# A change to a kernel

A Trainium2 kernel in raw Bass. Each change is traced through the code before it is run; then its result is given, and at the end why.

## The inputs

From the reference program:

~~~python
kernel_name = 'mk_metaformer_d2_conv_nchw128_r4_c515b0'
~~~

The reference program's inputs, by name, type and shape:

~~~text
x: float32 [4, 32, 28, 28]
L0_conv_w_shift1: float32 [32, 32, 1, 1]
L0_conv_w_add1: float32 [32, 32, 1, 1]
L0_conv_bn1_gamma: float32 [32]
L0_conv_bn1_beta: float32 [32]
L0_conv_bn1_mean: float32 [32]
L0_conv_bn1_var: float32 [32]
L0_conv_w_shift2: float32 [32, 32, 3, 3]
L0_conv_w_add2: float32 [32, 32, 3, 3]
L0_conv_bn2_gamma: float32 [32]
L0_conv_bn2_beta: float32 [32]
L0_conv_bn2_mean: float32 [32]
L0_conv_bn2_var: float32 [32]
L0_ffn_ffn_w1: float32 [33, 19, 32, 128]
L0_ffn_ffn_b1: float32 [33, 19, 128]
L0_ffn_ffn_w2: float32 [33, 19, 128, 32]
L0_ffn_ffn_b2: float32 [33, 19, 32]
L0_ffn_wq: float32 [33, 19, 32, 32]
L0_ffn_wk: float32 [33, 19, 32, 32]
L0_ffn_wv: float32 [33, 19, 32, 32]
L0_ffn_wo: float32 [33, 19, 32, 32]
L0_ffn_attn_mask: bool [33, 19]
L0_ffn_ffn_mask: bool [33, 19]
L1_conv_w1: float32 [32, 32, 3, 3]
L1_conv_b1: float32 [32]
L1_conv_w2: float32 [32, 32, 3, 3]
L1_conv_b2: float32 [32]
L1_conv_s_in: float32 [1]
L1_conv_s_a1: float32 [1]
L1_conv_s_a2: float32 [1]
L1_ffn_sigma: float32 [16]
L1_ffn_phi: float32 [1024, 16]
L1_ffn_M_u: float32 [4, 3, 32, 32]
L1_ffn_M_phi_plus: float32 [4, 16, 32, 32]
L1_ffn_M_phi_minus: float32 [4, 16, 32, 32]
L1_ffn_log_weights: float32 [4]
L1_ffn_gumbel: float32 [4]
~~~

## The kernel

This version passes the check below. Parts that the changes do not touch are left out, as marked.

~~~python
from contextlib import ExitStack, contextmanager
import concourse.bass as bass
from concourse import mybir
F32 = mybir.dt.float32
BF16 = mybir.dt.bfloat16
I32 = mybir.dt.int32
U32 = mybir.dt.uint32
U8 = mybir.dt.uint8
ALU = mybir.AluOpType
ACT = mybir.ActivationFunctionType
AX = mybir.AxisListType
ds = bass.ds
P = 128
NIMG, C, SIDE = 4, 32, 28
T = SIDE * SIDE
QU = T // 4
HT = T // 2
HROWS = SIDE // 2
PS_ = SIDE + 2
PADF = 904
NB, NOPS, HID = 33, 19, 128
STEPS = (3, 4, 3)
WARM = dict(inputs=6, means=4, deviations=4, choice=8, weights=8, exponentials=2, sums=2, copies=10)
SHORT = 7
OPW = 1024
QT, NQ = 112, 7
NK = 16
NPH = T // 2
QC, Q0 = (4 * QT, 3 * QT), (0, 4 * QT)
PR = 4
ADDS = (5, 4)
ADDED = (0, 5, 9)
LE, LO = NPH + 127, NPH + 128
MAGIC = 12582912.0
SCALE = float(C) ** -0.5
SEGS = [(0, 49, 3), (49, 98, 2), (98, 196, 1), (196, 392, 0)]
PC = dict(g=0, be=2, mu=4, va=6, cb=8, sc=10, lw=13, gu=17, sg=21, n=25)
# ... lines 38 to 44 left out
def on_scalar(c8, cg=0):
    return c8 in (1, 4, 6)
RG = 5
CQ = 8
NG = CQ + 9 * CQ
ON_ACT = [on_scalar(g % CQ) for g in range(NG)]
ACT_UPTO = [sum(ON_ACT[:g]) for g in range(NG + 1)]
DVE_UPTO = [g - a for g, a in enumerate(ACT_UPTO)]
# ... lines 53 to 66 left out
def build(nc, x, par, con, ws1, wa1c, wa1r, ws2, wa2c, wa2r, amt, fmt, fwa, fwb, aw,
          cw1, cw2, phe, pho, mpp, mpm, mu, out):
    with ExitStack() as ctx:
        def sb(name, shape, dt=F32):
            return ctx.enter_context(nc.sbuf_tensor(name, shape, dt))
        def sem(name):
            return ctx.enter_context(nc.semaphore(name))
        PS = ctx.enter_context(nc.psum_tensor("PS", [P, 8, 512], F32))
        X = sb("X", [P, T]); XN = sb("XN", [P, T])
        TMP = sb("TMP", [P, NIMG * PS_ * PS_])
        XC, SQ, SD, RS = (TMP[:, n * T:n * T + T] for n in range(4))
        SDC = sb("SDC", [P, QU]); RSC = sb("RSC", [P, QU]); Y1 = sb("Y1", [P, T])
        H1P = sb("H1P", [P, PADF]); S2P = sb("S2P", [P, PADF])
        Y2R = TMP[:, :].rearrange("p (b t) -> p b t", b=NIMG)
        X1 = sb("X1", [P, T]); HSUM = sb("H", [P, PS_ * SIDE]); H = HSUM[:, 0:T]
        pool_ = sb("pool_", [P, 2 * NQ * T + NK * (NPH + 1)])
        RING = pool_[:, 0:RG * NIMG * T].rearrange("p (n b t) -> p n b t", n=RG, b=NIMG)
        arena = pool_[:, 0:2 * NQ * T]
        HO = pool_[:, 2 * NQ * T:].rearrange("p (k t) -> p k t", k=NK)
        HIDT = arena[:, 0:4 * T].rearrange("p (n t) -> p n t", n=8)
        UEV = arena[:, 0:4 * T].rearrange("p (n t) -> p n t", n=8)
        HE = sb("HE", [P, NK, NPH])
        QZ = sb("QZ", [P, 4, T])
        Y1R = QZ
        PAR = sb("PAR", [P, PC["n"]]); CON = sb("CON", [P, CC["n"]])
# ... lines 92 to 94 left out
        BN = sb("BN", [P, 24])
        AMT = sb("AMT", [P, NOPS * NB], U8); FMT = sb("FMT", [P, NOPS * NB], U8)
        AMF = HSUM[:, 0:NOPS * NB]; KEYT = sb("KEYT", [P, NOPS * NB])
        LOOK = sb("LOOK", [P, NOPS * NB]); NEXT = sb("NEXT", [P, NOPS]); CAND = sb("CAND", [P, NOPS]); MX8 = sb("MX8", [P, 8])
        KMAX = sb("KMAX", [P, 1]); PREV = sb("PREV", [P, 1])
        KINT = sb("KINT", [P, 1], I32); PINT = sb("PINT", [P, 1], I32)
# ... lines 101 to 104 left out
        VT = sb("VT", [P, NIMG, NQ * C])
        TOPS = sb("TOPS", [P, 2 * NQ, NIMG]); REST = sb("REST", [P, NQ, NIMG])
        MB = sb("MB", [P, NQ, P], BF16); MROW = sb("MROW", [P, T], BF16)
        IDB = sb("IDB", [P, QT], BF16); MINUS = sb("MINUS", [P, QT], BF16)
        XS9 = Y1
        UT = WS2[:, 0:8, :]
        KEYS = Y1; QT_ = QZ[:, 0, :]
        NUM = RS; DEN = SD
        PT = arena[:, 0:PR * NIMG * QC[0]].rearrange("p (n b t) -> p n b t", n=PR, b=NIMG)
        ACC = arena[:, PR * NIMG * QC[0]:(PR + 1) * NIMG * QC[0]].rearrange("p (b t) -> p b t", b=NIMG)
        CW1 = sb("CW1", [P, 9 * P]); CW2 = sb("CW2", [P, 9 * P])
        CQ1 = sb("CQ1", [P, 9 * P], BF16); CQ2 = sb("CQ2", [P, 9 * P], BF16)
        XQP = H1P[:, 0:PADF // 2].bitcast(BF16); HQP = H1P[:, PADF // 2:PADF].bitcast(BF16)
        WS1N = CQ2[:, 0:2 * C].bitcast(F32)
        WS2N = CQ1[:, 0:9 * 2 * C].bitcast(F32).rearrange("p (k m) -> p k m", k=9)
        NMG = sb("NMG", [P, 1])
        WMX = sb("WMX", [P, 2]); WRW = sb("WRW", [P, 2]); QS = sb("QS", [P, 24])
        MPP = sb("MPP", [P, 4, P]); MPM = sb("MPM", [P, 4, P]); MSC = sb("MSC", [P, 4, P])
        ASEG = sb("ASEG", [P, 2, 4, P]); MUR = sb("MUR", [P, 4, 96]); MUS = sb("MUS", [P, 4, 96])
        MUL = sb("MUL", [P, 4, C]); ULAG = QZ
        WSM = sb("WSM", [P, 48]); WIX = sb("WIX", [P, 8], U32)
        UPZ = CW1[:, 0:2 + 1024]
        URV = CW2[:, 0:1024]
        def con_(name, w=None, rows=P):
            a = CC[name]
            return CON[0:rows, a:a + (w or P)]
        def par_(name, i=0, w=1):
            return PAR[:, PC[name] + i:PC[name] + i + w]
        def half(ap, h):
            return ap[:, h * HT:(h + 1) * HT]
        def quarter(ap, q):
            return ap[:, q * QU:(q + 1) * QU]
        def rows(ap, h, dh=0, dw=0):
            v = ap[:, 0:PS_ * PS_].rearrange("p (a b) -> p a b", a=PS_)
            return v[:, h * HROWS + dh:h * HROWS + dh + HROWS, dw:dw + SIDE]
        def bank(b, w=HT, rows_=slice(0, P)):
            return PS[rows_, b, 0:w]
        def window(tap):
            v = Y2R.rearrange("p b (r c) -> p b r c", r=PS_)
            return v[:, :, tap // 3:tap // 3 + SIDE, tap % 3:tap % 3 + SIDE]
        def inner(b0, h, n=2):
            v = Y2R.rearrange("p b (r c) -> p b r c", r=PS_)
            return v[:, b0:b0 + n, 1 + h * HROWS:1 + h * HROWS + HROWS, 1:1 + SIDE]
        def grid(ap):
            return ap.rearrange("p (a b) -> p a b", b=SIDE)
        SEL = {True: con_("sel1", 256).rearrange("p (c m) -> p c m", c=CQ),
               False: con_("sel2", 256).rearrange("p (c m) -> p c m", c=CQ)}
        def by_image(src, n, c0=0, w=None):
            return [(slice(32 * b, 32 * b + 32), bass.AP(src.tensor, c0 + 8 * n * b, [[32 * n, 4], [n, 8], [1, w or n]])) for b in range(NIMG)]
        s = {n: sem(n) for n in (
            "sp_woke idle_src corr_in ws_rep x_low_in x_in par_in con_in wa1_in w_a_in sum_in mask_in ws2_in cw_in strip_in mst_in "
            "ln_mean ln_cent ln_sq ln_var ln_sd ln_rs ln_bc ln_out con_mean con_head "
            "bn_sd bn_ready bn_chain pads zeroed c1_done y1_ready ring_free dve_unit act_unit adder_done "
            "h1_ready c2_done y2_ready s2_done s2_ready xs9_ready xs9_chain h2_ready x1_tmp x1_ready "
            "key_chain key_ready row_done decided "
            "ffn_wa ffn_wb att_w ffn_h1 hid_act hid_dve ffn_out ffn_h bias_kept att_proj keys_done q_done v_proj v_done "
            "sc_done st_done top_step top_split top_rows row_act row_dve exp_done acc_done den_done pv_done num_out den_out att_scaled att_wo att_h "
            "wmx_part wmx_rows wmx_row wmx_bc q_sc q_chain cq_chain cq_done x2_ready q_xin cc_done cv_relu cv_q x3_ready "
            "wexp w_fill w_soft u_mixed w_chain sg_ready d_chain d_ready lags_in ut_done ut_ready urv_ready u_done uev_act uev_dve mix_done y_ready stored"
        ).split()}
        ctx.enter_context(nc.allow_non_contiguous_dma("weights' rows are short"))
        block = ctx.enter_context(nc.Block())
        @block.sync
        def _(sp):
            sp.dma_start(half(X, 0), half(x, 0)).then_inc(s["x_in"], 16)
            for q, rows_ in by_image(par, PC["n"], 0, PC["cb"]):
                sp.dma_start(PAR[q, 0:PC["cb"]], rows_).then_inc(s["par_in"], 16)
            sp.dma_start(PAR[:, PC["cb"]:], par[:, PC["cb"]:]).then_inc(s["par_in"], 16)
            sp.dma_start(WS1N, bass.AP(ws1.tensor, 0, [[C * P + C, NIMG], [P, C], [1, C]])).then_inc(s["wa1_in"], 16)
            sp.dma_start(WA1[:, :], bass.AP(wa1c.tensor, 0, [[CQ, 4], [C, C], [1, CQ]])).then_inc(s["wa1_in"], 16)
            for b in range(NIMG):
                for g in range(4):
                    sp.dma_start(WS2N[32 * b + 8 * g:32 * b + 8 * g + 8, :, :],
                                 bass.AP(ws2.tensor, (32 * g + 8 * b) * 9 * P + C * b, [[9 * P, 8], [P, 9], [1, C]])).then_inc(s["ws2_in"], 16)
            for q, rows_ in by_image(con, CC["n"], CC["dmask"], 1):
                sp.dma_start(DMK[q, :], rows_).then_inc(s["sum_in"], 16)
            for q, rows_ in by_image(wa1r, C):
                sp.dma_start(WA1R[q, :], rows_).then_inc(s["sum_in"], 16)
            for q, rows_ in by_image(wa2r, 9 * C):
                sp.dma_start(WA2R[q, :], rows_).then_inc(s["sum_in"], 16)
            for q in range(4):
                sp.dma_start(WA2[32 * q:32 * q + 32, :], bass.AP(wa2c.tensor, CQ * q, [[9 * C, C], [C, 9], [1, CQ]])).then_inc(s["w_a_in"], 16)
            sp.dma_start(AMT[0:1, :], amt).then_inc(s["mask_in"], 16)
            sp.dma_start(FMT[0:1, :], fmt).then_inc(s["mask_in"], 16)
            sp.dma_start(HE[:, :, :], bass.AP(phe.tensor, 0, [[1, P], [LE, NK], [1, NPH]])).then_inc(s["strip_in"], 16)
            sp.wait_ge(s["adder_done"], 2)
            sp.dma_start(HO[:, :, :], bass.AP(pho.tensor, 0, [[1, P], [LO, NK], [1, NPH + 1]])).then_inc(s["strip_in"], 16)
            code = sp.alloc_register("sp_code"); which = sp.alloc_register("sp_which")
            raw = sp.alloc_register("sp_raw")
            chosen = sp.alloc_register("sp_chosen")
            def fetch():
                sp.load(raw, KINT[0:1, 0:1], bass_reorder=False)
                sp.reg_mov(code, sp.snap(raw) & (OPW - 1))
                c = sp.snap(code, min_val=0, max_val=4 * NB + 7)
                op = NOPS - (sp.snap(raw, min_val=0, max_val=(NOPS + 1) * OPW - 1) >> OPW.bit_length() - 1)
                sp.reg_mov(which, (NB - (c >> 2)) * NOPS + op)
                w = sp.snap(which, min_val=0, max_val=NB * NOPS - 1)
                with sp.If((c & 1) > 0):
                    sp.dma_start(W4R[:, :, :].rearrange("p i m -> p (i m)"),
                                 aw[ds(w, 1), :, :].broadcast_to([NIMG, C, 4 * C])).then_inc(s["att_w"], 16)
                    sp.nop()
                with sp.If((c & 2) > 0):
                    sp.dma_start(W1R[:, :],
                                 fwa[ds(w, 1), :, :].broadcast_to([NIMG, C, HID + 1])).then_inc(s["ffn_wa"], 16)
                    sp.dma_start(W2S[:, :], fwb[ds(w, 1), :, :].rearrange("a h d -> (a h) d")).then_inc(s["ffn_wb"], 16)
                    sp.nop()
            sp.wait_ge(s["decided"], 1)
            fetch()
            sp.reg_mov(chosen, 1)
            with active_steps(sp, code):
                n = sp.snap(chosen, min_val=1, max_val=NB)
                sp.wait_ge(s["decided"], n + 1)
                sp.sem_inc(s["sp_woke"], 1)
                sp.reg_add(chosen, chosen, 1)
                fetch()
            sp.wait_ge(s["ln_out"], 8)
            for b in range(NIMG):
                for lag in range(3):
                    sp.dma_start(ULAG[32 * lag:32 * lag + 32, b, :], UPZ[32 * b:32 * b + 32, 2 - lag:2 - lag + T]).then_inc(s["lags_in"], 16)
            sp.wait_ge(s["y_ready"], 2)
            sp.dma_start(out, Y1[:, :]).then_inc(s["stored"], 16)
            sp.wait_ge(s["stored"], 16)
        @block.gpsimd
        def _(g):
            hd = CC["head"]
            g.dma_start(CON[:, 0:QU], con[:, 0:QU]).then_inc(s["con_mean"], 16)
            g.dma_start(CON[:, QU:hd], con[:, QU:hd]).then_inc(s["con_head"], 16)
            g.dma_start(CON[:, hd:], con[:, hd:]).then_inc(s["con_in"], 16)
            g.memset(H1P[:, :], 0.0).then_inc(s["pads"], 1)
            g.memset(S2P[:, :], 0.0).then_inc(s["pads"], 1)
            g.wait_ge(s["wa1_in"], 32)
            g.tensor_copy(WS1[:, :].rearrange("p (n m) -> p n m", n=4),
                          WS1N.unsqueeze(1).to_broadcast([P, 4, C])).then_inc(s["ws_rep"], 1)
            g.wait_ge(s["con_in"], 16)
            g.tensor_copy(CORRN[0:C, :].rearrange("p (a c) -> p a c", a=4),
                          con_("corr").rearrange("p (a b c) -> p a b c", a=4, b=NIMG)[0:C, :, 0, :]).then_inc(s["corr_in"], 1)
            g.dma_start(MPP[:, :, :], mpp).then_inc(s["mst_in"], 16)
            g.dma_start(MPM[:, :, :], mpm).then_inc(s["mst_in"], 16)
            for b in range(NIMG):
                g.dma_start(MUR[32 * b:32 * b + 32, :, :], mu).then_inc(s["mst_in"], 16)
            g.dma_start(CW1[:, :], cw1).then_inc(s["cw_in"], 16)
            g.dma_start(CW2[:, :], cw2).then_inc(s["cw_in"], 16)
            g.wait_ge(s["ws2_in"], 256)
            for tap in range(9):
                g.tensor_copy(WS2[:, tap, :].rearrange("p (n m) -> p n m", n=4),
                              WS2N[:, tap, :].unsqueeze(1).to_broadcast([P, 4, C])).then_inc(s["ws_rep"], 1)
            g.memset(MB[:, :, :], 0.0).then_inc(s["zeroed"], 1)
            g.memset(B2C[:, :], 0.0).then_inc(s["ffn_h"], 1)
            g.memset(MINUS[:, :], -1.0).then_inc(s["zeroed"], 1)
            g.tensor_copy(IDB[:, :], con_("ident", QT)).then_inc(s["zeroed"], 1)
            g.wait_ge(s["ln_out"], 2)
            edge = Y2R.rearrange("p b (r c) -> p b r c", r=PS_)
            for e in (edge[:, :, 0, :], edge[:, :, PS_ - 1, :], edge[:, :, 1:1 + SIDE, 0], edge[:, :, 1:1 + SIDE, PS_ - 1]):
                g.memset(e, 0.0).then_inc(s["pads"], 1)
            g.wait_ge(s["adder_done"], 2)
            g.memset(H1P[:, :], 0.0).then_inc(s["pads"], 1)
            g.wait_ge(s["cq_done"], 2)
            g.memset(UPZ, 0.0).then_inc(s["zeroed"], 1)
            g.memset(URV, 0.0).then_inc(s["zeroed"], 1)
        @block.scalar
        def _(a):
            def norm(k, eps):
                for h in range(2):
                    a.wait_ge(s["ln_cent"], 2 * k + h + 1)
                    a.activation(half(SQ, h), half(XC, h), ACT.Square).then_inc(s["ln_sq"], 1)
                a.wait_ge(s["ln_var"], k + 1)
                a.activation(SDC[:, :], bank(2, QU), ACT.Sqrt, bias=con_(eps, 1)).then_inc(s["ln_sd"], 1)
            a.dma_start(half(X, 1), half(x, 1)).then_inc(s["x_low_in"], 16)
            a.wait_ge(s["con_head"], 16)
            a.activation(WSM[:, 44:45], con_("eps6", 1), ACT.Sqrt)
            norm(0, "eps6")
            a.wait_ge(s["par_in"], 80)
            a.activation(BN[:, 0:2], par_("va", 0, 2), ACT.Sqrt, bias=con_("eps5", 1)).then_inc(s["bn_sd"], 1)
            a.activation(WSM[:, 36:40], par_("sg", 0, 4), ACT.Sqrt).then_inc(s["sg_ready"], 1)
            a.wait_ge(s["sg_ready"], 1)
            a.activation(WSM[:, 40:44], WSM[:, 36:40], ACT.Sqrt).then_inc(s["sg_ready"], 1)
# ... lines 281 to 283 left out
            for h in range(2):
                a.wait_ge(s["c1_done"], h + 1)
                a.activation(Y1R[:, 0:2, h * HT:h * HT + HT], PS[:, 4 - 4 * h:6 - 4 * h, 0:HT], ACT.Copy).then_inc(s["y1_ready"], 1)
            a.wait_ge(s["y1_ready"], 4)
            a.wait_ge(s["wa1_in"], 32)
            for g in range(CQ):
                if ON_ACT[g]:
                    if g >= RG:
                        a.wait_ge(s["ring_free"], g - RG + 1)
                    a.activation(RING[:, g % RG, :, :], Y1R[:, :, :], ACT.Abs, bias=WA1[:, g:g + 1],
                                 scale=-1.0).then_inc(s["act_unit"], 1)
            a.wait_ge(s["adder_done"], 1)
            a.wait_ge(s["bn_ready"], 1)
            a.wait_ge(s["pads"], 1)
            for h in range(2):
                a.activation(rows(H1P, h, 1, 1), grid(bank(6 + h)), ACT.Relu, bias=BN[:, 10:11],
                             scale=BN[:, 8:9]).then_inc(s["h1_ready"], 1)
            a.wait_ge(s["pads"], 6)
            a.wait_ge(s["c2_done"], 1)
            for c in range(2):
# ... lines 304 to 348 left out
                    def sums_out(ch):
                        a.wait_ge(s["pv_done"], k * 14 + (NQ * ch + NQ))
                        a.activation(NUM[:, Q0[ch]:Q0[ch] + QC[ch]], bank(6, QC[ch]), ACT.Copy).then_inc(s["num_out"], 1)
# ... lines 352 to 409 left out
        def _(v):
            nln = 0
            nb = 1
            def bl(ins):
                nonlocal nb
                nb += 1
                ins.then_inc(s["bn_chain"], 1)
                v.wait_ge(s["bn_chain"], nb)
            def batch_norms():
                v.wait_ge(s["sum_in"], 16 * 12)
                v.tensor_reduce(BN[:, 2:3], WA1R[:, :], AX.X, ALU.add)
                bl(v.tensor_reduce(BN[:, 3:4], WA2R[:, :], AX.X, ALU.add))
                v.wait_ge(s["bn_sd"], 1)
                bl(v.reciprocal(BN[:, 4:6], BN[:, 0:2]))
                bl(v.tensor_tensor(BN[:, 6:8], BN[:, 4:6], par_("g", 0, 2), ALU.mult))
                v.tensor_scalar(BN[:, 8:10], BN[:, 6:8], -1.0, None, ALU.mult)
                v.wait_ge(s["con_in"], 16)
                bl(v.scalar_tensor_tensor(BN[:, 12:14], BN[:, 2:4], DMK[:, 0:1], par_("mu", 0, 2), ALU.mult, ALU.subtract))
                bl(v.tensor_tensor(BN[:, 14:16], BN[:, 12:14], BN[:, 6:8], ALU.mult))
                v.tensor_tensor(BN[:, 10:12], BN[:, 14:16], par_("be", 0, 2), ALU.add).then_inc(s["bn_ready"], 1)
            def norm(k, src, dst, between=None):
                for h in range(2):
                    v.wait_ge(s["ln_mean"], 2 * k + h + 1)
                    v.tensor_tensor(half(XC, h), half(src, h), bank(h), ALU.subtract).then_inc(s["ln_cent"], 1)
                if between:
                    between()
                v.wait_ge(s["ln_sd"], k + 1)
                v.reciprocal(RSC[:, :], SDC[:, :]).then_inc(s["ln_rs"], 1)
                for h in range(2):
                    v.wait_ge(s["ln_bc"], 2 * k + h + 1)
                    v.tensor_tensor(dst(h), half(XC, h), bank(h), ALU.mult).then_inc(s["ln_out"], 1)
            nw = 0
            def wl(ins):
                nonlocal nw
                nw += 1
                ins.then_inc(s["w_chain"], 1)
                v.wait_ge(s["w_chain"], nw)
            def gates():
                v.wait_ge(s["par_in"], 80)
                wl(v.tensor_tensor(WSM[:, 0:4], par_("lw", 0, 4), par_("gu", 0, 4), ALU.add))
                v.tensor_reduce(WSM[:, 13:14], WSM[:, 0:4], AX.X, ALU.max).then_inc(s["bn_chain"], 1)
                v.wait_ge(s["bn_chain"], 1)
                wl(v.tensor_scalar(WSM[:, 4:8], WSM[:, 0:4], WSM[:, 13:14], None, ALU.subtract))
            v.memset(XC[:, 0:QU], 0.0).then_inc(s["idle_src"], 1)
            v.memset(NMG[:, :], -MAGIC)
            v.memset(WSM[:, 16:24], -1.0).then_inc(s["w_fill"], 1)
            v.wait_ge(s["x_in"], 16)
            v.wait_ge(s["x_low_in"], 16)
            norm(0, X, lambda h: half(XN, h), gates)
            for h in range(2):
                v.wait_ge(s["c1_done"], h + 1)
                v.tensor_copy(Y1R[:, 2:4, h * HT:h * HT + HT], PS[:, 6 - 4 * h:8 - 4 * h, 0:HT]).then_inc(s["y1_ready"], 1)
            v.wait_ge(s["y1_ready"], 4)
            v.wait_ge(s["wa1_in"], 32)
            for g in range(CQ):
                if not ON_ACT[g]:
                    if g >= RG:
                        v.wait_ge(s["ring_free"], g - RG + 1)
                    v.tensor_scalar(RING[:, g % RG, :, :], Y1R[:, :, :], WA1[:, g:g + 1], None,
                                    ALU.max).then_inc(s["dve_unit"], 1)
            batch_norms()
            v.wait_ge(s["cw_in"], 32)
            v.tensor_reduce(WMX[:, 0:1], CW1[:, :], AX.X, ALU.max, apply_absolute_value=True).then_inc(s["wmx_part"], 1)
            v.tensor_reduce(WMX[:, 1:2], CW2[:, :], AX.X, ALU.max, apply_absolute_value=True).then_inc(s["wmx_part"], 1)
            b4 = con_("blk4", NB, 1).unsqueeze(1).to_broadcast([1, NOPS, NB])
            kt = KEYT[0:1, :].rearrange("p (o b) -> p o b", o=NOPS)
            lk = LOOK[0:1, :].rearrange("p (o b) -> p o b", o=NOPS)
            def look_ahead():
                v.tensor_tensor(lk, b4, PREV[0:1, :].unsqueeze(2).to_broadcast([1, NOPS, NB]), ALU.is_lt)
                v.drain()
                v.tensor_tensor(lk, lk, kt, ALU.mult)
                v.drain()
                v.tensor_reduce(NEXT[0:1, :], lk, AX.X, ALU.max)
                v.drain()
                v.tensor_tensor(NEXT[0:1, :], NEXT[0:1, :], con_("opw", NOPS, 1), ALU.add)
                v.drain()
            def past():
                v.tensor_single_scalar(PINT[0:1, :], KINT[0:1, :], OPW - 4, ALU.bitwise_and)
                v.drain()
                v.tensor_copy(PREV[0:1, :], PINT[0:1, :])
                v.drain()
# ... lines 491 to 502 left out
            def ql(ins):
                nonlocal nq
                nq += 1
                ins.then_inc(s["q_chain"], 1)
                v.wait_ge(s["q_chain"], nq)
            def widest():
                v.wait_ge(s["wmx_rows"], 1)
                v.tensor_reduce(WRW[0:1, :], PS[0:1, 0, 0:256].rearrange("p (a b) -> p a b", a=2), AX.X, ALU.max).then_inc(s["wmx_row"], 1)
            def scales():
                v.wait_ge(s["wmx_bc"], 1)
                ql(v.tensor_scalar(QS[:, 0:2], PS[:, 1, 0:2], 1.0 / 127.0, None, ALU.mult))
                v.reciprocal(QS[:, 2:4], QS[:, 0:2]).then_inc(s["q_sc"], 1)
                ql(v.reciprocal(QS[:, 4:7], par_("sc", 0, 3)))
                ql(v.tensor_tensor(QS[:, 8:10], QS[:, 0:2], par_("sc", 0, 2), ALU.mult))
                ql(v.reciprocal(QS[:, 12:14], QS[:, 8:10]))
                ql(v.tensor_tensor(QS[:, 14:16], par_("cb", 0, 2), QS[:, 12:14], ALU.mult))
# ... lines 519 to 521 left out
            def box(step):
                if step == 0:
                    v.wait_ge(s["s2_ready"], 2)
                    v.tensor_tensor(hs, y2[:, :, 0:SIDE], y2[:, :, 1:1 + SIDE], ALU.add).then_inc(s["xs9_chain"], 1)
                else:
                    v.wait_ge(s["xs9_chain"], step)
                if step == 1:
                    v.tensor_tensor(hs, hs, y2[:, :, 2:2 + SIDE], ALU.add).then_inc(s["xs9_chain"], 1)
                if step == 2:
                    v.tensor_tensor(xs, hs[:, 0:SIDE, :], hs[:, 1:1 + SIDE, :], ALU.add).then_inc(s["xs9_chain"], 1)
                if step == 3:
                    v.tensor_tensor(xs, xs, hs[:, 2:2 + SIDE, :], ALU.add).then_inc(s["xs9_ready"], 1)
            nd = 0
            def dl(ins):
                nonlocal nd
                nd += 1
                ins.then_inc(s["d_chain"], 1)
            def mixers(par_i, step):
                v.wait_ge(s["d_chain"], nd)
                if step == 0:
                    v.wait_ge(s["mst_in"], 16 * 6)
                    dl(v.tensor_tensor(MSC[:, :, :], MPP[:, :, :], MPM[:, :, :], (ALU.add, ALU.subtract)[par_i]))
                if step == 1:
                    v.wait_ge(s["sg_ready"], 2)
                    for i in range(4):
                        m = MSC[:, i, :].rearrange("p (g e) -> p g e", g=4)
                        dl(v.tensor_tensor(m, m, WSM[:, 40:44].unsqueeze(2).to_broadcast([P, 4, C]), ALU.mult))
                if step == 2:
                    dl(v.tensor_scalar(ASEG[:, par_i, 0, :], MSC[:, 0, :], WSM[:, 24:25], None, ALU.mult))
                if step > 2:
                    i = step - 2
                    dl(v.scalar_tensor_tensor(ASEG[:, par_i, i, :], MSC[:, i, :], WSM[:, 24 + i:25 + i], ASEG[:, par_i, i - 1, :],
                                              ALU.mult, ALU.add))
            def u_mixers(i):
                v.wait_ge(s["u_mixed"], i)
                if i == 0:
                    v.tensor_scalar(MUS[:, 0, :], MUR[:, 0, :], WSM[:, 24:25], None, ALU.mult).then_inc(s["u_mixed"], 1)
                else:
                    v.scalar_tensor_tensor(MUS[:, i, :], MUR[:, i, :], WSM[:, 24 + i:25 + i], MUS[:, i - 1, :],
                                           ALU.mult, ALU.add).then_inc(s["u_mixed"], 1)
            def quantised(i, step):
                src = (CW1, CW2)[i]
                if step == 0:
                    v.wait_ge(s["q_sc"], 1)
                    v.tensor_scalar(src[:, :], src[:, :], QS[:, 2 + i:3 + i], -128.0, ALU.mult, ALU.max).then_inc(s["cq_chain"], 1)
                if step == 1:
                    v.wait_ge(s["cq_chain"], 2 * i + 1)
                    v.tensor_scalar(src[:, :], src[:, :], 127.0, MAGIC, ALU.min, ALU.add).then_inc(s["cq_chain"], 1)
            def biases():
                ql(v.tensor_scalar(QS[:, 14:16], QS[:, 14:16], -2.0 ** 31, 2.0 ** 31, ALU.max, ALU.min))
                ql(v.tensor_scalar(QS[:, 16:18], QS[:, 14:16], MAGIC, -MAGIC, ALU.add, ALU.add))
                ql(v.tensor_tensor(QS[:, 18:20], QS[:, 14:16], QS[:, 14:16], ALU.mult))
                ql(v.tensor_scalar(QS[:, 18:20], QS[:, 18:20], 2.0 ** 44, None, ALU.is_lt))
                ql(v.tensor_tensor(QS[:, 16:18], QS[:, 16:18], QS[:, 14:16], ALU.subtract))
                ql(v.tensor_tensor(QS[:, 16:18], QS[:, 16:18], QS[:, 18:20], ALU.mult))
                ql(v.tensor_tensor(QS[:, 16:18], QS[:, 16:18], QS[:, 14:16], ALU.add))
                ql(v.tensor_tensor(QS[:, 10:12], QS[:, 16:18], QS[:, 8:10], ALU.mult))
            v.wait_ge(s["mask_in"], 32)
            nk = 0
            def kl(ins):
                nonlocal nk
                nk += 1
                ins.then_inc(s["key_chain"], 1)
                v.wait_ge(s["key_chain"], nk)
            for step in range(6):
                mixers(0, step)
            for i in range(4):
                u_mixers(i)
            v.wait_ge(s["pads"], 6)
            v.wait_ge(s["c2_done"], 1)
            for c in range(2):
                v.tensor_copy(inner(0, 1, 4)[64 * c:64 * c + 64],
                              PS[64:128, 0:4, 0:HT].rearrange("p b (r c) -> p b r c", r=HROWS)).then_inc(s["y2_ready"], 1)
            v.wait_ge(s["y2_ready"], 4)
            v.wait_ge(s["w_a_in"], 64)
            for n in range(9 * CQ):
# ... lines 598 to 609 left out
                    kl(v.tensor_copy(KEYT[0:1, :], FMT[0:1, :]))
                if n in (22, 24, 28, 30, 34, 36):
                    mixers(1, (22, 24, 28, 30, 34, 36).index(n))
                if n in (50, 52):
                    quantised(0, (n - 50) // 2)
                if n in (54, 56):
                    quantised(1, (n - 54) // 2)
                if not ON_ACT[g]:
                    v.wait_ge(s["ring_free"], g - RG + 1)
                    v.tensor_scalar(RING[:, g % RG, :, :].rearrange("p b (r c) -> p b r c", r=SIDE), window(n // CQ),
                                    WA2[:, n:n + 1], None, ALU.max).then_inc(s["dve_unit"], 1)
            kl(v.scalar_tensor_tensor(KEYT[0:1, :], KEYT[0:1, :], 2.0, AMF[0:1, :], ALU.mult, ALU.add))
            kl(v.tensor_scalar(AMF[0:1, :], KEYT[0:1, :], 0.0, None, ALU.is_gt))
            af = AMF[0:1, :].rearrange("p (o b) -> p o b", o=NOPS)
            kl(v.tensor_tensor(af, af, b4, ALU.mult))
            v.tensor_tensor(kt, kt, af, ALU.add).then_inc(s["key_ready"], 1)
            v.memset(PREV[0:1, :], 1e6).then_inc(s["key_ready"], 1)
            v.wait_ge(s["key_ready"], 2)
# ... lines 628 to 635 left out
            def decide(count):
                v.wait_ge(s["row_done"], count)
                row = PS[0:1, 6, 0:NOPS]
                v.tensor_reduce(KMAX[0:1, :], row, AX.X, ALU.max)
                v.drain()
                v.scalar_tensor_tensor(CAND[0:1, :], row, KMAX[0:1, :], NEXT[0:1, :], ALU.is_equal, ALU.mult)
                v.drain()
                v.tensor_reduce(KMAX[0:1, :], CAND[0:1, :], AX.X, ALU.max)
                v.drain()
                v.tensor_copy(KINT[0:1, :], KMAX[0:1, :]).then_inc(s["decided"], 1)
                v.drain()
            def residual():
                v.tensor_tensor(X[:, :], X1[:, :], H[:, :], ALU.add).then_inc(s["x2_ready"], 1)
# ... lines 649 to 668 left out
                        v.tensor_reduce(TOPS[0:QT, u, :], PS[0:QT, 4 - 4 * (u % 2):8 - 4 * (u % 2), 0:HT], AX.X, ALU.max).then_inc(s["top_step"], 1)
# ... lines 670 to 682 left out
                    def added(ch, i):
                        st, w = NQ * ch + i, QC[ch]
                        v.wait_ge(s["exp_done"], k * 28 + (2 * st + 2))
                        if i > 1:
                            v.wait_ge(s["acc_done"], k * ADDED[2] + (ADDED[ch] + i - 1))
                        v.tensor_tensor(ACC[0:QT, :, 0:w], PT[0:QT, (st - 1) % PR, :, 0:w] if i == 1 else ACC[0:QT, :, 0:w],
                                        PT[0:QT, st % PR, :, 0:w], ALU.add).then_inc(s["acc_done"], 1)
# ... lines 690 to 723 left out
            norm(2, X, lambda h: half(XN, h))
            def hold(src, recip, low, high, tmp):
                ql(v.tensor_scalar(tmp, src, recip, low, ALU.mult, ALU.max))
                ql(v.tensor_scalar(tmp, tmp, high, MAGIC, ALU.min, ALU.add))
            v.wait_ge(s["pads"], 7)
            for h in range(2):
                v.wait_ge(s["ln_out"], 4 + h + 1)
                hold(half(XN, h), QS[:, 4:5], -128.0, 127.0, half(SD, h))
                v.tensor_scalar(rows(XQP, h, 1, 1), grid(half(SD, h)), -MAGIC, None, ALU.add).then_inc(s["q_xin"], 1)
            for h in range(2):
                v.wait_ge(s["cv_relu"], h + 1)
                hold(half(SQ, h), QS[:, 5:6], 0.0, 255.0, half(XC, h))
                v.tensor_scalar(rows(HQP, h, 1, 1), grid(half(XC, h)), -MAGIC, None, ALU.add).then_inc(s["cv_q"], 1)
            for h in range(2):
                v.wait_ge(s["cv_relu"], 2 + h + 1)
                hold(half(SQ, h), QS[:, 6:7], 0.0, 255.0, half(SD, h))
                ql(v.tensor_scalar(half(RS, h), half(SD, h), -MAGIC, None, ALU.add))
                v.scalar_tensor_tensor(half(X1, h), half(RS, h), par_("sc", 2), half(X, h), ALU.mult, ALU.add).then_inc(s["x3_ready"], 1)
            v.wait_ge(s["x3_ready"], 2)
            v.wait_ge(s["zeroed"], 5)
            norm(3, X1, lambda h: UPZ[:, 2 + h * HT:2 + (h + 1) * HT])
            v.wait_ge(s["ut_done"], 2)
            v.tensor_copy(UT[:, 4:8, :], PS[:, 5, 0:512].rearrange("p (i m) -> p i m", i=4)).then_inc(s["ut_ready"], 1)
            for u in range(1, 64, 2):
                v.wait_ge(s["u_done"], u + 1)
                if u >= 8:
                    v.wait_ge(s["mix_done"], u // 4 - 1)
                v.tensor_copy(UEV[:, u % 8, :], bank(u % 6)).then_inc(s["uev_dve"], 1)
            v.wait_ge(s["mix_done"], 16)
            x3 = X1[:, :].rearrange("p (t a) -> p t a", a=2)
            y = Y1[:, :].rearrange("p (t a) -> p t a", a=2)
            for a2 in range(2):
                v.tensor_tensor(y[:, :, a2], x3[:, :, a2], bank(6 + a2), ALU.add).then_inc(s["y_ready"], 1)
        @block.tensor
        def _(t):
            def mm(out_, lhsT, rhs, start=True, stop=True):
                return t.matmul(out_, lhsT, rhs, start=start, stop=stop, skip_group_check=True)
            def keep_warm(n, src=CON, b=3):
                for _ in range(n):
                    mm(bank(b, QU), src[:, 0:P], src[:, 0:QU])
            def bridge(b=3):
                mm(bank(b, 1), con_("ident"), CON[:, 0:1])
            def spread(h, to):
                for q in (2 * h, 2 * h + 1):
                    last = mm(PS[:, to + h, QU * (q % 2):QU * (q % 2) + QU], con_("spread", 512)[:, P * q:P * q + P], RSC[:, :])
                return last
            def norm(k, src, ready=None):
                for h in range(2):
                    if k == 0:
                        t.wait_ge(s["x_low_in" if h else "x_in"], 16)
                    if ready:
                        t.wait_ge(s[ready], h + 1)
                    mm(bank(h), con_("bones"), half(src, h)).then_inc(s["ln_mean"], 1)
                keep_warm(WARM["means"])
                for q in range(4):
                    t.wait_ge(s["ln_sq"], 2 * k + q // 2 + 1)
                    last = mm(PS[32 * q:32 * q + 32, 2, 0:QU], con_("vsel", C), quarter(SQ, q))
                last.then_inc(s["ln_var"], 1)
                keep_warm(WARM["deviations"])
                if k == 0:
                    t.wait_ge(s["con_head"], 16)
                t.wait_ge(s["ln_rs"], k + 1)
                for h in range(2):
                    spread(h, 0).then_inc(s["ln_bc"], 1)
            t.wait_ge(s["idle_src"], 1)
            keep_warm(WARM["inputs"], XC)
            t.wait_ge(s["con_mean"], 16)
            norm(0, X)
            t.wait_ge(s["ws_rep"], 1)
            for h in range(2):
                t.wait_ge(s["ln_out"], h + 1)
                for b in range(NIMG):
                    q = slice(32 * b, 32 * b + 32)
                    last = mm(bank(4 - 4 * h + b), WS1[q, :], half(XN, h)[q, :])
                last.then_inc(s["c1_done"], 1)
            def group(g, fresh=False):
                t.wait_ge(s["dve_unit"], DVE_UPTO[g + 1])
                t.wait_ge(s["act_unit"], ACT_UPTO[g + 1])
                for h in range(2):
                    for b in range(NIMG):
                        last = mm(PS[32 * b:32 * b + 32, 6 + h, 0:HT], SEL[ON_ACT[g]][:, g % CQ, :], half(RING[:, g % RG, b, :], h), fresh, False)
                last.then_inc(s["ring_free"], 1)
            t.wait_ge(s["con_in"], 16)
            t.wait_ge(s["y1_ready"], 4)
            t.wait_ge(s["corr_in"], 1)
            for h in range(2):
                for b in range(NIMG):
                    mm(PS[32 * b:32 * b + 32, 6 + h, 0:HT], CORRN[0:C, :], half(Y1R[0:C, b, :], h), True, False)
            for g in range(CQ):
                group(g)
            mm(PS[0:1, 5, 500:501], CON[:, 0:1], CON[:, 0:1]).then_inc(s["adder_done"], 1)
            for _ in range(SHORT):
                mm(PS[0:1, 5, 500:501], CON[:, 0:1], CON[:, 0:1])
# ... lines 817 to 831 left out
            for n in range(9 * CQ):
                if n == 8:
                    t.wait_ge(s["wmx_part"], 2)
                    for i in range(2):
                        last = mm(PS[0:1, 0, 128 * i:128 * i + 128], WMX[:, i:i + 1], con_("ident"))
                    last.then_inc(s["wmx_rows"], 1)
                if n == 26:
                    t.wait_ge(s["wmx_row"], 1)
                    mm(PS[:, 1, 0:2], con_("ones", P, 1), WRW[0:1, :]).then_inc(s["wmx_bc"], 1)
                group(CQ + n, n == 0)
            t.wait_ge(s["xs9_ready"], 1)
            for h in range(2):
                last = mm(bank(6 + h), con_("ident"), half(XS9, h), False, False)
            last.then_inc(s["adder_done"], 1)
            norm(1, X1, "x1_ready")
            t.wait_ge(s["ln_out"], 3)
            def token_row():
                mm(PS[0:1, 6, 0:32], H[:, 0:1], con_("ident", 32)).then_inc(s["row_done"], 1)
                keep_warm(WARM["choice"])
            token_row()
# ... lines 852 to 858 left out
            with active_steps(t, code) as c:
                keep_warm(WARM["weights"])
                with t.If((c & 1) > 0):
# ... lines 862 to 872 left out
                    for u in range(2 * NQ):
# ... lines 874 to 877 left out
                        else:
                            t.wait_ge(s["top_step"], k * 14 + (u - 1))
                        for b in range(NIMG):
                            q = slice(32 * b, 32 * b + 32)
                            last = mm(PS[0:QT, 4 - 4 * h + b, 0:HT], QT_[q, QT * j:QT * j + QT], half(KEYS, h)[q])
                        last.then_inc(s["sc_done"], 1)
                    t.wait_ge(s["top_step"], k * 14 + (2 * NQ - 1))
                    bridge(4)
                    for j in range(NQ):
                        for b in range(NIMG):
                            q = slice(32 * b, 32 * b + 32)
                            last = mm(PS[0:QT, 4 + b, C * j:C * j + C], H[q, QT * j:QT * j + QT], W4R[q, 2, :])
                    last.then_inc(s["v_proj"], 1)
                    t.wait_ge(s["v_done"], k + 1)
                    keep_warm(WARM["exponentials"], b=4)
                    t.wait_ge(s["top_split"], k + 1)
                    for j in range(NQ):
# ... lines 895 to 923 left out
                        def sums(of, start, stop):
                            for b in range(NIMG):
                                last = mm(bank(7, QC[ch], slice(32 * b, 32 * b + 32)), con_("ones", C, QT), of[0:QT, b, 0:QC[ch]], start, stop)
                            return last
# ... lines 928 to 977 left out
            n = t.snap(chosen, min_val=1, max_val=NB + 1)
            t.wait_ge(s["x2_ready"], n)
            norm(2, X)
            t.wait_ge(s["cq_done"], 2)
            for i, (w, src) in enumerate(((CQ1, XQP), (CQ2, HQP))):
                for h in range(2):
                    for tap in range(9):
                        if h == 0 and tap in (0, 6):
                            t.wait_ge(s["cv_q" if i else "q_xin"], tap // 6 + 1)
                        last = mm(grid(bank(4 + h)), w[:, P * tap:P * tap + P], rows(src, h, tap // 3, tap % 3), tap == 0, tap == 8)
                    last.then_inc(s["cc_done"], 1)
            norm(3, X1, "x3_ready")
            t.wait_ge(s["ln_out"], 8)
            def direct(a2):
                for lo, hi, sgm in SEGS:
                    for b in range(NIMG):
                        last = mm(PS[32 * b:32 * b + 32, 6 + a2, lo:hi], MUL[0:96, sgm, :],
                                  ULAG[0:96, b, a2 + 2 * lo:a2 + 2 * hi - 1:2], False, False)
                return last
# ... lines 997 to 1021 left out
            def mixed(grp):
                g, a2, odd = grp // 4, (grp // 2) % 2, grp % 2
                t.wait_ge(s["uev_act"], 2 * grp + 2)
                t.wait_ge(s["uev_dve"], 2 * grp + 2)
                for lo, hi, sgm in SEGS:
                    for b in range(4):
                        last = mm(PS[32 * b:32 * b + 32, 6 + a2, lo:hi], ASEG[:, odd, sgm, 32 * g:32 * g + 32],
                                  UEV[:, (4 * grp + b) % 8, lo:hi], grp in (0, 2) and lo == 0, False)
                last.then_inc(s["mix_done"], 1)
# ... lines 1031 to 1071 left out
def _diag(w):
    import numpy as np
    z = np.zeros((NIMG, C, w.shape[1], NIMG, C), w.dtype)
    for b in range(NIMG):
        z[b, :, :, b, :] = w
    return z.reshape(P, w.shape[1], P)
def _layout(i):
# ... lines 1079 to 1081 left out
    co_of_bc = np.tile(np.arange(C), NIMG)
# ... lines 1083 to 1102 left out
    def mst(m):
        return m.reshape(4, 4, 4, C, C).transpose(2, 3, 0, 1, 4).reshape(P, 4, P)
    def conv(w):
        return _diag(w.reshape(C, C, 9).transpose(1, 2, 0)).reshape(P, 9 * P)
    return {
        "x": i["x"].reshape(P, T), "par": par, "con": _constants(),
        "ws1": _diag(i["L0_conv_w_shift1"].reshape(C, 1, C).transpose(2, 1, 0)).reshape(P, P),
        "wa1c": np.tile(i["L0_conv_w_add1"].reshape(C, C).T, (NIMG, 1)),
        "wa1r": i["L0_conv_w_add1"].reshape(C, C)[co_of_r],
        "ws2": ws2r,
        "wa2c": np.tile(wa2.transpose(1, 2, 0).reshape(C, 9 * C), (NIMG, 1)),
# ... lines 1114 to 1123 left out
def kernel(**inputs):
    import numpy as np
    import concourse.bacc as bacc
    from concourse.bass_utils import run_bass_kernel_spmd
    arrays = {k: np.ascontiguousarray(v) for k, v in _layout({k: np.asarray(v) for k, v in inputs.items()}).items()}
    nc = bacc.Bacc("TRN2", target_bir_lowering=False, num_devices=1)
    args = [nc.dram_tensor(f"in_{n}", a.shape, mybir.dt.from_np(a.dtype), kind="ExternalInput").ap() for n, a in arrays.items()]
    out = nc.dram_tensor("out_y", (P, T), F32, kind="ExternalOutput").ap()
    build(nc, *args, out)
    r = run_bass_kernel_spmd(nc, [{f"in_{n}": a for n, a in arrays.items()}], core_ids=[0])
    return r.results[0]["out_y"].reshape(NIMG, C, SIDE, SIDE)
~~~

## The check

Each version is built for the chip and then run in the instruction-level simulator with its race detector on. The run must end, and the outputs must be finite and agree with the reference within bounds. A version can fail by a data race, a semaphore race, a deadlock, NaN or inf, wrong values, a read of memory that it has not written, or a refusal by the build. The simulator fills memory that was never written with NaN and refuses most reads of bytes that still belong to an earlier tile.

## Change 1, to the kernel above

~~~diff
--- before.py
+++ after.py
@@ -20,7 +20,7 @@
 PADF = 904
 NB, NOPS, HID = 33, 19, 128
 STEPS = (3, 4, 3)
-WARM = dict(inputs=6, means=4, deviations=4, choice=8, weights=8, exponentials=2, sums=2, copies=10)
+WARM = dict(inputs=6, means=4, squares=2, deviations=4, choice=8, weights=8, exponentials=2, sums=2, copies=11, evictions=3, relus=4, values=3)
 SHORT = 7
 OPW = 1024
 QT, NQ = 112, 7
@@ -106,6 +106,7 @@
         TOPS = sb("TOPS", [P, 2 * NQ, NIMG]); REST = sb("REST", [P, NQ, NIMG])
         MB = sb("MB", [P, NQ, P], BF16); MROW = sb("MROW", [P, T], BF16)
         IDB = sb("IDB", [P, QT], BF16); MINUS = sb("MINUS", [P, QT], BF16)
+        CEN = sb("CEN", [P, P])
         XS9 = Y1
         UT = WS2[:, 0:8, :]
         KEYS = Y1; QT_ = QZ[:, 0, :]
@@ -153,13 +154,13 @@
             return [(slice(32 * b, 32 * b + 32), bass.AP(src.tensor, c0 + 8 * n * b, [[32 * n, 4], [n, 8], [1, w or n]])) for b in range(NIMG)]
         s = {n: sem(n) for n in (
             "sp_woke idle_src corr_in ws_rep x_low_in x_in par_in con_in wa1_in w_a_in sum_in mask_in ws2_in cw_in strip_in mst_in "
-            "ln_mean ln_cent ln_sq ln_var ln_sd ln_rs ln_bc ln_out con_mean con_head "
-            "bn_sd bn_ready bn_chain pads zeroed c1_done y1_ready ring_free dve_unit act_unit adder_done "
+            "cen_ready ln_mean ln_cent ln_sq ln_var ln_sd ln_rs ln_bc ln_out con_mean con_head "
+            "bn_sd bn_ready bn_chain pads zeroed c1_done y1_ready y1_dve ring_free dve_unit act_unit adder_done "
             "h1_ready c2_done y2_ready s2_done s2_ready xs9_ready xs9_chain h2_ready x1_tmp x1_ready "
             "key_chain key_ready row_done decided "
             "ffn_wa ffn_wb att_w ffn_h1 hid_act hid_dve ffn_out ffn_h bias_kept att_proj keys_done q_done v_proj v_done "
             "sc_done st_done top_step top_split top_rows row_act row_dve exp_done acc_done den_done pv_done num_out den_out att_scaled att_wo att_h "
-            "wmx_part wmx_rows wmx_row wmx_bc q_sc q_chain cq_chain cq_done x2_ready q_xin cc_done cv_relu cv_q x3_ready "
+            "wmx_part wmx_rows wmx_row wmx_bc q_sc q_chain cq_chain cq_done x2_ready q_xin cc_done cv_relu cv_q x3_ready x3_sum "
             "wexp w_fill w_soft u_mixed w_chain sg_ready d_chain d_ready lags_in ut_done ut_ready urv_ready u_done uev_act uev_dve mix_done y_ready stored"
         ).split()}
         ctx.enter_context(nc.allow_non_contiguous_dma("weights' rows are short"))
@@ -252,6 +253,7 @@
             g.memset(B2C[:, :], 0.0).then_inc(s["ffn_h"], 1)
             g.memset(MINUS[:, :], -1.0).then_inc(s["zeroed"], 1)
             g.tensor_copy(IDB[:, :], con_("ident", QT)).then_inc(s["zeroed"], 1)
+            g.tensor_tensor(CEN[:, :], con_("ident"), con_("bones"), ALU.subtract).then_inc(s["cen_ready"], 1)
             g.wait_ge(s["ln_out"], 2)
             edge = Y2R.rearrange("p b (r c) -> p b r c", r=PS_)
             for e in (edge[:, :, 0, :], edge[:, :, PS_ - 1, :], edge[:, :, 1:1 + SIDE, 0], edge[:, :, 1:1 + SIDE, PS_ - 1]):
@@ -265,8 +267,11 @@
         def _(a):
             def norm(k, eps):
                 for h in range(2):
-                    a.wait_ge(s["ln_cent"], 2 * k + h + 1)
-                    a.activation(half(SQ, h), half(XC, h), ACT.Square).then_inc(s["ln_sq"], 1)
+                    if k == 0:
+                        a.wait_ge(s["ln_cent"], h + 1)
+                    else:
+                        a.wait_ge(s["ln_mean"], 2 * k + h + 1)
+                    a.activation(half(SQ, h), half(XC, h) if k == 0 else bank(h), ACT.Square).then_inc(s["ln_sq"], 1)
                 a.wait_ge(s["ln_var"], k + 1)
                 a.activation(SDC[:, :], bank(2, QU), ACT.Sqrt, bias=con_(eps, 1)).then_inc(s["ln_sd"], 1)
             a.dma_start(half(X, 1), half(x, 1)).then_inc(s["x_low_in"], 16)
@@ -284,7 +289,8 @@
             for h in range(2):
                 a.wait_ge(s["c1_done"], h + 1)
                 a.activation(Y1R[:, 0:2, h * HT:h * HT + HT], PS[:, 4 - 4 * h:6 - 4 * h, 0:HT], ACT.Copy).then_inc(s["y1_ready"], 1)
-            a.wait_ge(s["y1_ready"], 4)
+            a.wait_ge(s["y1_ready"], 2)
+            a.wait_ge(s["y1_dve"], 2)
             a.wait_ge(s["wa1_in"], 32)
             for g in range(CQ):
                 if ON_ACT[g]:
@@ -427,14 +433,20 @@
                 bl(v.scalar_tensor_tensor(BN[:, 12:14], BN[:, 2:4], DMK[:, 0:1], par_("mu", 0, 2), ALU.mult, ALU.subtract))
                 bl(v.tensor_tensor(BN[:, 14:16], BN[:, 12:14], BN[:, 6:8], ALU.mult))
                 v.tensor_tensor(BN[:, 10:12], BN[:, 14:16], par_("be", 0, 2), ALU.add).then_inc(s["bn_ready"], 1)
-            def norm(k, src, dst, between=None):
+            def norm(k, src, dst, between=None, after=None):
                 for h in range(2):
-                    v.wait_ge(s["ln_mean"], 2 * k + h + 1)
-                    v.tensor_tensor(half(XC, h), half(src, h), bank(h), ALU.subtract).then_inc(s["ln_cent"], 1)
+                    if k == 0:
+                        v.wait_ge(s["ln_mean"], h + 1)
+                        v.tensor_tensor(half(XC, h), half(src, h), bank(h), ALU.subtract).then_inc(s["ln_cent"], 1)
+                    else:
+                        v.wait_ge(s["ln_sq"], 2 * k + h + 1)
+                        v.tensor_copy(half(XC, h), bank(h)).then_inc(s["ln_cent"], 1)
                 if between:
                     between()
                 v.wait_ge(s["ln_sd"], k + 1)
                 v.reciprocal(RSC[:, :], SDC[:, :]).then_inc(s["ln_rs"], 1)
+                if after:
+                    after()
                 for h in range(2):
                     v.wait_ge(s["ln_bc"], 2 * k + h + 1)
                     v.tensor_tensor(dst(h), half(XC, h), bank(h), ALU.mult).then_inc(s["ln_out"], 1)
@@ -458,8 +470,9 @@
             norm(0, X, lambda h: half(XN, h), gates)
             for h in range(2):
                 v.wait_ge(s["c1_done"], h + 1)
-                v.tensor_copy(Y1R[:, 2:4, h * HT:h * HT + HT], PS[:, 6 - 4 * h:8 - 4 * h, 0:HT]).then_inc(s["y1_ready"], 1)
-            v.wait_ge(s["y1_ready"], 4)
+                v.tensor_copy(Y1R[:, 2:4, h * HT:h * HT + HT], PS[:, 6 - 4 * h:8 - 4 * h, 0:HT]).then_inc(s["y1_dve"], 1)
+            v.wait_ge(s["y1_ready"], 2)
+            v.wait_ge(s["y1_dve"], 2)
             v.wait_ge(s["wa1_in"], 32)
             for g in range(CQ):
                 if not ON_ACT[g]:
@@ -585,8 +598,6 @@
                 v.wait_ge(s["key_chain"], nk)
             for step in range(6):
                 mixers(0, step)
-            for i in range(4):
-                u_mixers(i)
             v.wait_ge(s["pads"], 6)
             v.wait_ge(s["c2_done"], 1)
             for c in range(2):
@@ -610,6 +621,8 @@
                     kl(v.tensor_copy(KEYT[0:1, :], FMT[0:1, :]))
                 if n in (22, 24, 28, 30, 34, 36):
                     mixers(1, (22, 24, 28, 30, 34, 36).index(n))
+                if n in (10, 12, 16, 18):
+                    u_mixers((10, 12, 16, 18).index(n))
                 if n in (50, 52):
                     quantised(0, (n - 50) // 2)
                 if n in (54, 56):
@@ -737,11 +750,12 @@
             for h in range(2):
                 v.wait_ge(s["cv_relu"], 2 + h + 1)
                 hold(half(SQ, h), QS[:, 6:7], 0.0, 255.0, half(SD, h))
-                ql(v.tensor_scalar(half(RS, h), half(SD, h), -MAGIC, None, ALU.add))
-                v.scalar_tensor_tensor(half(X1, h), half(RS, h), par_("sc", 2), half(X, h), ALU.mult, ALU.add).then_inc(s["x3_ready"], 1)
-            v.wait_ge(s["x3_ready"], 2)
+                v.tensor_scalar(half(RS, h), half(SD, h), -MAGIC, par_("sc", 2), ALU.add, ALU.mult).then_inc(s["x3_ready"], 1)
+            def summed():
+                v.wait_ge(s["x3_ready"], 2)
+                v.tensor_tensor(X1[:, :], X[:, :], RS[:, :], ALU.add).then_inc(s["x3_sum"], 1)
             v.wait_ge(s["zeroed"], 5)
-            norm(3, X1, lambda h: UPZ[:, 2 + h * HT:2 + (h + 1) * HT])
+            norm(3, X1, lambda h: UPZ[:, 2 + h * HT:2 + (h + 1) * HT], None, summed)
             v.wait_ge(s["ut_done"], 2)
             v.tensor_copy(UT[:, 4:8, :], PS[:, 5, 0:512].rearrange("p (i m) -> p i m", i=4)).then_inc(s["ut_ready"], 1)
             for u in range(1, 64, 2):
@@ -750,6 +764,7 @@
                     v.wait_ge(s["mix_done"], u // 4 - 1)
                 v.tensor_copy(UEV[:, u % 8, :], bank(u % 6)).then_inc(s["uev_dve"], 1)
             v.wait_ge(s["mix_done"], 16)
+            v.wait_ge(s["x3_sum"], 1)
             x3 = X1[:, :].rearrange("p (t a) -> p t a", a=2)
             y = Y1[:, :].rearrange("p (t a) -> p t a", a=2)
             for a2 in range(2):
@@ -767,14 +782,20 @@
                 for q in (2 * h, 2 * h + 1):
                     last = mm(PS[:, to + h, QU * (q % 2):QU * (q % 2) + QU], con_("spread", 512)[:, P * q:P * q + P], RSC[:, :])
                 return last
-            def norm(k, src, ready=None):
+            def norm(k, src, ready=None, summed=None):
+                if k == 1:
+                    t.wait_ge(s["cen_ready"], 1)
                 for h in range(2):
                     if k == 0:
                         t.wait_ge(s["x_low_in" if h else "x_in"], 16)
                     if ready:
                         t.wait_ge(s[ready], h + 1)
-                    mm(bank(h), con_("bones"), half(src, h)).then_inc(s["ln_mean"], 1)
-                keep_warm(WARM["means"])
+                    if summed:
+                        last = mm(bank(h), CEN[:, :], half(summed, h), False, True)
+                    else:
+                        last = mm(bank(h), CEN[:, :] if k else con_("bones"), half(src, h))
+                    last.then_inc(s["ln_mean"], 1)
+                keep_warm(WARM["squares" if k else "means"])
                 for q in range(4):
                     t.wait_ge(s["ln_sq"], 2 * k + q // 2 + 1)
                     last = mm(PS[32 * q:32 * q + 32, 2, 0:QU], con_("vsel", C), quarter(SQ, q))
@@ -804,7 +825,10 @@
                         last = mm(PS[32 * b:32 * b + 32, 6 + h, 0:HT], SEL[ON_ACT[g]][:, g % CQ, :], half(RING[:, g % RG, b, :], h), fresh, False)
                 last.then_inc(s["ring_free"], 1)
             t.wait_ge(s["con_in"], 16)
-            t.wait_ge(s["y1_ready"], 4)
+            t.wait_ge(s["y1_dve"], 1)
+            keep_warm(WARM["evictions"], b=6)
+            t.wait_ge(s["y1_ready"], 2)
+            t.wait_ge(s["y1_dve"], 2)
             t.wait_ge(s["corr_in"], 1)
             for h in range(2):
                 for b in range(NIMG):
@@ -843,6 +867,7 @@
             for h in range(2):
                 last = mm(bank(6 + h), con_("ident"), half(XS9, h), False, False)
             last.then_inc(s["adder_done"], 1)
+            keep_warm(WARM["relus"])
             norm(1, X1, "x1_ready")
             t.wait_ge(s["ln_out"], 3)
             def token_row():
@@ -888,6 +913,7 @@
                             q = slice(32 * b, 32 * b + 32)
                             last = mm(PS[0:QT, 4 + b, C * j:C * j + C], H[q, QT * j:QT * j + QT], W4R[q, 2, :])
                     last.then_inc(s["v_proj"], 1)
+                    keep_warm(WARM["values"], b=0)
                     t.wait_ge(s["v_done"], k + 1)
                     keep_warm(WARM["exponentials"], b=4)
                     t.wait_ge(s["top_split"], k + 1)
@@ -986,7 +1012,11 @@
                             t.wait_ge(s["cv_q" if i else "q_xin"], tap // 6 + 1)
                         last = mm(grid(bank(4 + h)), w[:, P * tap:P * tap + P], rows(src, h, tap // 3, tap % 3), tap == 0, tap == 8)
                     last.then_inc(s["cc_done"], 1)
-            norm(3, X1, "x3_ready")
+                if i == 0:
+                    t.wait_ge(s["ln_out"], 6)
+                    for h in range(2):
+                        mm(bank(h), CEN[:, :], half(X, h), True, False)
+            norm(3, X, "x3_ready", RS)
             t.wait_ge(s["ln_out"], 8)
             def direct(a2):
                 for lo, hi, sgm in SEGS:
~~~

### Trace

1. The hunks in order.
   - `WARM`: adds squares=2, evictions=3, relus=4, values=3; copies goes from 10 to 11.
   - New SBUF buffer `CEN` [128,128] F32, 512 bytes per partition.
   - New semaphores `cen_ready`, `y1_dve`, `x3_sum`.
   - Pool: `CEN = ident - bones`, placed before `g.wait_ge(s["ln_out"], 2)`.
   - Scalar `norm`: for k>0 it squares `bank(h)` after `ln_mean`.
   - Both `y1_ready` waits of 4 become `y1_ready` 2 plus `y1_dve` 2.
   - Vector `norm`: for k>0 it copies `bank(h)` to `XC` after `ln_sq`; a new `after` hook.
   - `u_mixers` moves from before the adder loop to n = 10, 12, 16, 18.
   - `RS` becomes the scaled value; the `X1` sum moves into `summed`; a final wait on `x3_sum`.
   - Tensor `norm`: `CEN` as weights for k>0, optional accumulation over bank 0/1.
   - Warm matmuls: evictions in bank 6, relus in bank 3, values in bank 0.
   - Between the two convolutions: `CEN` times `X` opens banks 0 and 1.

2. `y1_ready`/`y1_dve` and the evictions. c1 with h=0 fills banks 4..7, and h=1 fills banks 0..3. Vector's first copy reads `6:8` and makes `y1_dve` 1. Only Vector raises `y1_dve`, so 1 names the first copy. `keep_warm(3, b=6)` follows that wait and writes bank 6 columns 0:196; Scalar reads banks 4, 5, 0 and 1. Bank 6 is free. The correction matmuls with start True then reopen bank 6. Ordered.

3. Vector `norm` for k=1. Tensor writes bank 0 with `CEN` (symmetric if bones is the averaging matrix, whose values come from `_constants`, left out), giving centred data directly. Scalar waits `ln_mean` 3, squares bank 0, raises `ln_sq` to 3; Vector waits `ln_sq` 3 and copies bank 0. Scalar may be in bank 1 while Vector is in bank 0: different banks. The spread into banks 0 and 1 waits `ln_rs`, raised behind the two copies on Vector, whose queue is strict FIFO. Does Scalar overwrite `SQ`, which lies in `Y2R`, too early? The units that read `window` raise `dve_unit`/`act_unit`, and Tensor waits on those before `ln_mean`. That closes it for the readers of `window`.

4. `CEN` on Pool: who writes its two sources? `CON` arrives in three DMAs: `0:QU` under `con_mean`, `QU:hd` under `con_head`, the rest under `con_in`. In norm 0, Tensor uses `con_("bones")` after `con_mean` and x waits alone, so bones sits in the first piece. The table's offsets are left out, but that use places it. Pool's waits before the subtraction are `wa1_in` 32, `con_in` 16 and `ws2_in` 256. The two weight semaphores come from SP DMAs that wait for nothing, and `con_in` counts only the third `CON` DMA.

5. Does issue order on the Pool queue close it? The Trainium skill's page "DMA: Bandwidth & Descriptors" says that DMAs, even through one engine and queue, are not ordered in completion; it points to the completion semaphore for their order. `g.wait_ge(s["ln_out"], 2)`, which would carry `con_mean` through Tensor, Scalar and Vector, stands after the new instruction. So nothing explicit orders the read of `bones` after the DMA under `con_mean`. How strictly the simulator treats one queue is not shown. An open race candidate.

6. `u_mixers` at n = 10, 12, 16, 18. Each waits `u_mixed` i with i = 0..3, raised by the preceding call on the same engine. `WSM[:, 24:28]` and `mst_in` are already needed by `mixers(0, ...)`, which still runs before the loop. The consumers of `MUS` lie in lines left out; the printed lines show no wait on `u_mixed` before the loop.

7. `RS` and norm 3. `tensor_scalar(..., -MAGIC, par_("sc", 2), ALU.add, ALU.mult)` takes one immediate and one [P,1] pointer, a legal form. `hold` ends in a chained wait, so `SD` is complete. Each half raises `x3_ready` on Vector, which Tensor waits at h+1 before multiplying `half(RS, h)`.

8. The accumulation. After the first convolution Tensor waits `ln_out` 6 (two per norm, so norm 2 is finished reading banks 0 and 1), then opens banks 0 and 1 with True. The second convolution writes banks 4 and 5 only, and a start there clears bits in its own bank. The `RS` matmul with False adds to bank 0 or 1. The result is CEN·(X+RS). Wait values are reached: `q_xin` follows `ln_out` 5 and 6 and precedes the second convolution, so no cycle. `summed` fills `X1` on Vector after `x3_ready` 2, and the final add waits `x3_sum` 1. Sound.

9. Relus: `keep_warm(4)` writes bank 3 after `xs9_ready` and the last group. Vector read banks 0..3 at `y2_ready`, before its ring units, which the groups wait for. No printed reader of bank 3 remains.

10. Values: `keep_warm(3, b=0)` after `v_proj`. Score trip u writes banks `4 - 4*h + b`, while the reduction reads `PS[0:QT, 4 - 4 * (u % 2):8 - 4 * (u % 2), 0:HT]`. Trip u=0 reads banks 4..7; u=1 reads banks 0..3; u=12 reads banks 4..7; the last, u=13, reads banks 0..3 and raises `top_step` to 14 when k=0.

11. Which count does Tensor hold when it writes bank 0? Before the V projection stands `t.wait_ge(s["top_step"], k * 14 + (2 * NQ - 1))`, which is 13: reductions u=0..12 are done, so banks 4..7 are free for `bridge(4)` and the V outputs. Reduction u=13 of banks 0..3 is not covered. The V loop, 28 matmuls into banks 4..7, contains no wait. Then `keep_warm(WARM["values"], b=0)` writes bank 0, columns 0:196, on all 128 partitions. In the earlier version the next matmuls stood behind `v_done` and were sent to bank 4.

12. Could another line order it? `v_done` and `top_split` are both waited for after the new matmuls. Nothing printed between `sc_done` of u=13 and the write to bank 0 waits for that reduction. The reduction covers 4·392 = 1568 elements at one per cycle on Vector, over 1.6 us, alongside 28 small matmuls, so overlap is realistic. The Trainium skill's PSUM page states that a TensorE write and a VectorE read on the same bank and quadrant at once collide. The warm matmul also overwrites scores that the maximum has yet to read. Whether an attention step runs depends on the chosen operations in `active_steps`, left out, but the branch is an ordinary part of this kernel.

13. Weighing. Two unordered pairs remain: the early read of `bones` by Pool, and the bank 0 write against reduction u=13. The first is met earliest and lies outside any branch; the second has no ordering line at all wherever attention runs. The norm rewrite, the accumulation and the new counts hold. The forecast is a data race, with wrong scores as a possible consequence behind it.

Verdict before the run: it fails with a data race (chance of passing: 9 in 100).

### Result

The version failed with a data race.

~~~text
PsumBankConflict: PSUM bank conflict (core 0): PE WRITE(PS) and the earlier DVE READ(PS) both use PSUM bank 0, partitions 0-31, and nothing orders them: the earlier instruction is DVE instruction #191 and engine PE is only synchronized with DVE instructions through #190.
Prior Instruction I-1331 : DVE TensorReduce wait:S[sc_done]>=R[DVE_tmp_1328] out=[dt.float32@TOPS_set+52:[[56, 112], [1, 4]]] in=[dt.float32@PS_set:[[4096, 112], [512, 4], [1, 392]]] op=AluOpType.max axis=AxisListType.X  update:S[top_step]++1
Current Instruction I-2887 :  PE Matmult out=[dt.float32@PS_set:[[4096, 128], [1, 196]]] in=[dt.float32@CON_set:[[2139, 128], [1, 196]], dt.float32@CON_set:[[2139, 128], [1, 128]]] start_tensor_calc=True stop_tensor_calc=True tile_size=(128, 128) tile_position=(0, 0) 
~~~

## Trying a fix

Step 11 of the trace found this: DVE instruction #191 is reduction u=13, whose `top_step` increment PE never awaits, and I-2887 is the first warm matmul in bank 0. PE holds DVE only through #190. Count 14 must precede it; banks 4..7 hold V.

~~~diff
--- before.py
+++ after.py
@@ -914,4 +914,5 @@
                             last = mm(PS[0:QT, 4 + b, C * j:C * j + C], H[q, QT * j:QT * j + QT], W4R[q, 2, :])
                     last.then_inc(s["v_proj"], 1)
+                    t.wait_ge(s["top_step"], k * 14 + (2 * NQ))
                     keep_warm(WARM["values"], b=0)
                     t.wait_ge(s["v_done"], k + 1)
~~~

The fourteenth increment comes from the last bank 0 reduction, so its completion orders the warm matmuls. It needs only `sc_done` values already raised, so no cycle shows. The run got past `CEN` and the relu matmuls without complaint. Remaining risk lies in left-out attention lines, in a fault after this point, such as norm 3's accumulation, or in wrong values at the end; none is visible in the printed lines. Chance of passing: 85 in 100.

The patched version passed the check.

The run confirms that count 14 orders the warm matmuls behind reduction u=13; the patched version was not run on a chip. The patch cures the fault and gives up only their overlap with that reduction. Behind `v_done`, in bank 4, was another place. "PE never awaits" is too strong: in a later attention step, `k * 14 + (u - 1)` passes 14. The other hunks were not tested alone.

## Why change 1 failed

The rule comes from the PSUM page: accesses by two engines to one bank and quadrant must be ordered. Before the change the wait for 13 sufficed, since `bridge(4)`, the V outputs and the next warm matmuls all used banks 4..7. On a chip an overlap gives `PSUM_COLLISION` and wrong reads, and the matmul could overwrite unread scores. How often they overlap there is not run.

The trace in hindsight. Steps 10 to 12 decided it.

False is step 5's "nothing explicit orders the read of `bones`", and with it step 13's "Two unordered pairs remain". All three `CON` loads go out from Pool over 128 partitions, so on 16 engines each. By the DMA page each engine's semaphore increment lands only after that engine's earlier writes, so `con_in` at 16 covers the first piece too. The patched version keeps this subtraction in place and raised no race, which settles the doubt for the checker only.

Step 1 miscounts: three `y1_ready` waits of 4 are split, on Scalar, Vector and Tensor, not two. Nothing in the verdict hangs on it.

Step 3 rested on `_constants`, step 4 on the unprinted offsets in `CC`, and step 6 on the unprinted consumers of `MUS`.

To carry over. When filler matmuls are given a new PSUM bank, find the last reader of that bank and compare the exact semaphore count already awaited with the count that reader raises; a wait one short may have sufficed only because other banks were written.
